# A change to a kernel

A Trainium2 kernel in raw Bass. Each change is traced through the code before it is run; then its result is given, and at the end why.

## The inputs

The reference program's inputs, by name, type and shape:

~~~text
L0_attn_x: float32 [2, 2048, 128]
L0_attn_wq1: float32 [64, 64]
L0_attn_bq1: float32 [64]
L0_attn_wk1: float32 [64, 64]
L0_attn_bk1: float32 [64]
L0_attn_wv1: float32 [64, 64]
L0_attn_bv1: float32 [64]
L0_attn_wo1: float32 [64, 64]
L0_attn_bo1: float32 [64]
L0_attn_wq2: float32 [64, 64]
L0_attn_bq2: float32 [64]
L0_attn_wk2: float32 [64, 64]
L0_attn_bk2: float32 [64]
L0_attn_wv2: float32 [64, 64]
L0_attn_bv2: float32 [64]
L0_attn_wo2: float32 [64, 64]
L0_attn_bo2: float32 [64]
L0_attn_g1: float32 [64]
L0_attn_be1: float32 [64]
L0_attn_g2: float32 [64]
L0_attn_be2: float32 [64]
L0_attn_w_ff1: float32 [512, 128]
L0_attn_b_ff1: float32 [512]
L0_attn_w_ff2: float32 [128, 512]
L0_attn_b_ff2: float32 [128]
L0_attn_g_ff: float32 [128]
L0_attn_be_ff: float32 [128]
L0_ffn_wg: float32 [32, 128]
L0_ffn_w1: float32 [32, 128, 128]
L0_ffn_w2: float32 [32, 128, 128]
L0_ffn_w3: float32 [32, 128, 128]
L0_ffn_sw1: float32 [128, 128]
L0_ffn_sw2: float32 [128, 128]
L0_ffn_sw3: float32 [128, 128]
L1_attn_in_proj_w: float32 [644, 128]
L1_attn_out_proj_w: float32 [128, 256]
L1_attn_A_log: float32 [4]
L1_attn_dt_bias: float32 [4]
L1_attn_Dparam: float32 [4]
L1_attn_ln_w: float32 [256]
L1_attn_ln_b: float32 [256]
L1_attn_ni_w: float32 [128]
L1_attn_ni_b: float32 [128]
L1_attn_no_w: float32 [128]
L1_attn_no_b: float32 [128]
L1_ffn_Wp1: float32 [128, 128]
L1_ffn_bp1: float32 [128]
L1_ffn_Wp2: float32 [128, 8]
L1_ffn_bp2: float32 [8]
L1_ffn_W1: float32 [8, 128, 256]
L1_ffn_b1: float32 [8, 256]
L1_ffn_W2: float32 [8, 256, 128]
L1_ffn_b2: float32 [8, 128]
L1_ffn_Wo: float32 [128, 128]
L1_ffn_bo: float32 [128]
~~~

## The kernel

This version passes the check below. Parts that the changes do not touch are left out, as marked.

~~~python
from contextlib import ExitStack
import concourse.bass as bass
import numpy as np
from concourse import mybir
ALU = mybir.AluOpType
ACT = mybir.ActivationFunctionType
F32 = mybir.dt.float32
BF16 = mybir.dt.bfloat16
X_AX = mybir.AxisListType.X
XY_AX = mybir.AxisListType.XY
P = 128
B, S, D = 2, 2048, 128
N = B * S
NT = N // P
NB = N // 512
# ... lines 16 to 20 left out
DI, DS, NH1, HP = 256, 64, 4, 64
# ... lines 22 to 24 left out
GT = 16
# ... lines 26 to 28 left out
TCH = S // P
# ... lines 30 to 35 left out
E, NG, KTOP, GTOP = 32, 8, 4, 4
CAP = int(1.25 * N * KTOP / E)
LN4, LN9 = NB, 5 * NB
TILE_BASE = 16 * E // 4
# ... lines 40 to 46 left out
VAR = {what: n + 1 for n, what in enumerate(
# ... lines 48 to 51 left out
RING = 12
# ... lines 53 to 55 left out
    def link(self, ins):
        ins.then_inc(self.sem, 1)
        self.n += 1
        self.eng.wait_ge(self.sem, self.base + self.n)
# ... lines 60 to 80 left out
def after(eng, sem, count):
    if not isinstance(count, int) or count > 0:
        eng.wait_ge(sem, count)
def build(nc, a, out):
    x_v = a["x"].rearrange("b (t p) d -> p (b t) d", p=P)
    out_v = out.rearrange("b (t p) d -> p (b t) d", p=P)
    with ExitStack() as ctx:
# ... lines 88 to 107 left out
        PS = ctx.enter_context(nc.psum_tensor("PS", [P, 8, 512], F32))
        PTF = PS[:, 7, :]
        X = sb("X", [P, NT, D])
        ident = sb("ident", [P, P])
# ... lines 112 to 126 left out
        SG = [sb(f"SG{i}", [P, 512]) for i in range(2)]
# ... lines 128 to 148 left out
        mvx = sb("mvx", [P, NT, 2])
        stacks = sb("stacks", [P, 8 * S], BF16)
        QS = [stacks[:, i * S:(i + 1) * S] for i in range(4)]
        KS = [stacks[:, (4 + i) * S:(5 + i) * S] for i in range(4)]
        VH = [sb(f"VH{i}", [P, TCH, 32]) for i in range(4)]
        probs = sb("probs", [P, RING * 512])
        PR = [probs[:, i * 1024:(i + 1) * 1024] for i in range(4)]
        stack_f = stacks[:, :].bitcast(F32)
        gt = [probs[:, i * 1024:(i + 1) * 1024].rearrange("p (t e) -> p t e", e=E) for i in range(6)]
        beaten, rank = (stack_f[:, i * NT * NG:(i + 1) * NT * NG].rearrange("p (t g) -> p t g", g=NG) for i in range(2))
# ... lines 159 to 164 left out
        hots = [by_expert(XNT[:, k * NT * E:(k + 1) * NT * E]) for k in range(KTOP)]
        hot_t, place = (waq[:, i:i + 2, :, :].rearrange("p i t c -> p (i t c)").rearrange("p (t e) -> p t e", e=E) for i in (0, 4))
        gate_room = ews.rearrange("p e m c -> p (e m c)")
        taken, before = (gate_room[:, i:i + 512].bitcast(BF16) for i in (3 * P, 3 * P + 512))
# ... lines 169 to 171 left out
        pb = lambda n: probs[:, n * 512:(n + 1) * 512]
# ... lines 173 to 180 left out
        YS = stacks[:, :].bitcast(F32).rearrange("p (t c) -> p t c", c=DI)
        bs = [sb(f"bs{i}", [P, B, DS]) for i in range(2)]
        DT = sb("DT", [P, NT, NH1])
        dtt = sb("dtt", [P, 2, NT, NH1])
        alog = sb("alog", [P, 3, NH1])
        NIN = 2 * DI + DS + NH1 + DS
        win, wout = stack_f[:, 4096:4096 + NIN], wff[:, 0:2 * D].rearrange("p (f d) -> p f d", d=D)
        sc_aff = sb("sc_aff", [P, 3, DI])
# ... lines 189 to 193 left out
        E2 = [by_head(probs[:, 0:512]), by_head(ym_flat[:, 2560:3072])]
        CTD = [by_head(probs[:, 512:1024]), by_head(ym_flat[:, 3072:3584])]
        E2b = [by_head(wa[2 + i].rearrange("p t c -> p (t c)")[:, 0:256].bitcast(BF16)) for i in range(2)]
        XS = [probs[:, 1024:1536], probs[:, 1536:2048], SG[0][:, :], SG[1][:, :]]
        BS = [bs[0][:, :, :], bs[1][:, :, :]] + [probs[:, 4608 + i * B * DS:4608 + (i + 1) * B * DS].rearrange("p (b n) -> p b n", b=B) for i in range(2)]
        BCT = [HH[i // 2][:, i % 2 * 2 * P:(i % 2 + 1) * 2 * P] for i in range(4)]
        RB = [heads(probs[:, 2048 + i * 512:2560 + i * 512].bitcast(BF16)) for i in range(2)]
        DMb = [ym_flat[:, 1024 + i * 512:1536 + i * 512].bitcast(BF16).rearrange("p (i t) -> p i t", t=P) for i in range(2)]
        BD = [heads(t) for t in (probs[:, 3072:3584], ym_flat[:, 2048:2560])]
        ldc = sb("ldc", [P, B, NH1])
        HS = sb("HS", [P, NH1, HP])
        hst2 = sb("hst2", [P, NH1, HP])
# ... lines 206 to 222 left out
        GP = 4
        GROUPS1 = NT // (2 * GP)
        wff_rest = wff[:, 5 * D:8 * D]
        bnA, bnB = (wff_rest[:, i * 12 * GP:(i + 1) * 12 * GP].rearrange("p (t c) -> p t c", c=6) for i in range(2))
        mvA, mvB = ([wff_rest[:, 24 * GP + (2 * n + i) * 4 * GP:24 * GP + (2 * n + i + 1) * 4 * GP].rearrange("p (t c) -> p t c", c=2) for i in range(2)] for n in range(2))
        OE = SG
        mxp = sb("mxp", [P, TCH, 2])
        nmx = sb("nmx", [P, 2, TCH])
        spl = sb("spl", [P, 2, 2 * P // TCH, TCH // 2], BF16)
        mT = [sb(f"mT{i}", [P, P], BF16) for i in range(2)]
# ... lines 233 to 240 stand in the diff
        hsb = sb("hsb", [2 * TCH, P])
        dve_chain, pool_chain = sem("dve_chain"), sem("pool_chain")
        ch = Chain(nc.vector, dve_chain)
        id_ld, c0_ld, c_ld = sem("id_ld"), sem("c0_ld"), sem("c_ld")
        ones_set = sem("ones_set")
        xz_ld = [sem(f"xz_ld{i}") for i in range(4)]
        var_ready, std_ready = sem("var_ready"), sem("std_ready")
# ... lines 248 to 250 left out
        nrm_ready, xc_ready = sem("nrm_ready"), sem("xc_ready")
        h_state, h_out = sem("h_state"), sem("h_out")
        qk_ready, v_ready, v_out, part0, rest, part1, part2, part2k = (
            sem(n) for n in ("qk_ready", "v_ready", "v_out", "part0", "rest", "part1", "part2", "part2k"))
# ... lines 255 to 263 left out
        at_sum, r_ready, y_ready, yT_ready, yT_out, f_ready, f_out, ff_ready, at_free = (
            sem(n) for n in ("at_sum", "r_ready", "y_ready", "yT_ready", "yT_out",
# ... lines 266 to 273 left out
         bd_ready, bd_out) = (sem(n) for n in ("xnn_ready", "xnnT_ready",
         "xnnT_out", "bct_ready", "bct_out", "bct_st", "zx_ready", "zx_out", "bd_ready", "bd_out"))
        zx_st = [sem("zx_st0"), sem("zx_st1")]
        b_st = [sem("b_st0"), sem("b_st1")]
        exp_in, exp_out = sem("exp_in"), sem("exp_out")
        tile_ld = [sem(f"tile_ld{i}") for i in range(4)]
# ... lines 280 to 285 stand in the diff
        g_hc = probs[:, 0:GT * DI].rearrange("p (t c) -> p t c", c=DI)
        g_y = YM.rearrange("p t c -> p (t c)")[0:B, :]
        g_b, g_c = HH[0][:, 0:GT], HH[0][:, GT:2 * GT]
        g_dec = HH[1][:, 0:GT * NH1].rearrange("p (t h) -> p t h", h=NH1)
        g_h = wa[5].rearrange("p t c -> p (t c)")[:, 0:DI].rearrange("p (h q) -> p h q", h=NH1)
        flag_set, lda_st, g_ld, g_dec_done, g_hc_done, g_mm, g_y_out, g_st = (
            sem(n) for n in ("flag_set", "lda_st", "g_ld", "g_dec_done", "g_hc_done", "g_mm", "g_y_out",
                             "g_st"))
# ... lines 294 to 302 left out
        fh_ready, fh_out, rt_ready, rt_out, fo_ready, gin_ready, g_ready, fin_ready = (
            sem(n) for n in ("fh_ready", "fh_out", "rt_ready", "rt_out", "fo_ready", "gin_ready", "g_ready", "fin_ready"))
        TRI = cst[:, P + 2:2 * P + 2]
        BELOW = cst[:, 2 * P + 2 + B:3 * P + 2 + B]
        rows_of = lambda b: slice(b * DS, (b + 1) * DS)
# ... lines 308 to 332 left out
        hz, hs = vp_[:, 0:512], vp_[0:2 * TCH, 512:512 + S]
# ... lines 334 to 343 left out
        def parts_of(w):
            return waq16[:, w * 3072:(w + 1) * 3072] if w < 2 else stacks[:, S + (w - 2) * 3072:S + (w - 1) * 3072]
# ... lines 346 to 351 left out
        def aff(i):
            return affine[:, i, :].unsqueeze(1).broadcast_to([P, TB, P])
# ... lines 354 to 356 left out
        def load_tokens(sp, e):
            sp.dma_start(xe_in[e % 4], xe_d[e * CAP:(e + 1) * CAP, :].rearrange("(t p) d -> p t d", p=P)).then_inc(tile_ld[e % 4], 16)
        @block.sync
        def _(sp):
            def hold(sem_, count):
                after(sp, sem_, count)
                if not isinstance(count, int):
                    sp.sem_inc(passed, 1)
            def load_x(i):
                half = slice(2 * TB * i, 2 * TB * (i + 1))
                sp.dma_start(X[:, half, :], x_v[:, half, :]).then_inc(xz_ld[i], 16)
            load_x(0)
            sp.dma_start(ident[:, :], a["ident"]).then_inc(id_ld, 16)
# ... lines 370 to 393 left out
            def load_first():
                hold(qkl_st, 16 * NB // 2)
                for o in (0, 64):
                    row = o
                    for r in range(3):
                        n = 3 - r
                        sp.dma_start(QS[0][row:row + n * DK, :], ql_d[r, 0:DK, 0:S].unsqueeze(0).broadcast_to([n, DK, S])).then_inc(qk_ld[0], 16)
                        sp.dma_start(KS[0][row:row + n * DK, :], kl_d[0:n, 0:DK, 0:S]).then_inc(qk_ld[0], 16)
# ... lines 402 to 408 left out
            def load_unit(u, g, b, w):
                hold(pv_done, TCH * (u - 3))
                for o in (0, 64):
                    row = o
                    for r in range(3):
                        n = 3 - r
                        q_src = ql_d[r, bass.ds(g * DK, DK), b * S:(b + 1) * S].unsqueeze(0).broadcast_to([n, DK, S])
                        sp.dma_start(QS[w][row:row + n * DK, :], q_src).then_inc(qk_ld[w], 16)
                        k_src = kl_d[0:n, bass.ds(g * DK, DK), b * S:(b + 1) * S]
                        sp.dma_start(KS[w][row:row + n * DK, :], k_src).then_inc(qk_ld[w], 16)
                        row += n * DK
            def store_half(u, g, b, half):
                hold(o_evac, 2 * u + half + 1)
                for jg in range(4):
                    col = b * S + half * 1024 + (jg % 2) * 512
# ... lines 424 to 426 left out
            def load_max(u, w, half, trip):
# ... lines 428 to 434 left out
                for o in (0, 64):
                    sp.dma_start(QS[w][o + KROWS:o + KROWS + 3, S // 2 * half:S // 2 * (half + 1)], mT[half][0:3 * TCH // 2, :]).then_inc(m_ld[w], 16)
# ... lines 437 to 442 left out
            def load_late():
# ... lines 444 to 449 left out
                sp.dma_start(sc_aff[:, :, :], a["sc_aff"].partition_broadcast(P)).then_inc(c_ld, 16)
            def group(k, last=False, clear=False):
                for w in range(4):
                    if clear:
                        for i in range(2):
                            sp.dma_start(xe_z[:, bass.ds(zn * (8 * k + 2 * w + i), zn), :], zt[:, :].unsqueeze(1).broadcast_to([P, zn, 2 * D])).then_inc(zero_st, 16)
# ... lines 456 to 467 left out
                    if last and w == 2:
                        for i in range(2):
                            hold(sc_st[i], 64 * NT // 2)
# ... lines 471 to 487 left out
            def load_attn(j):
                c = slice(j * 512, (j + 1) * 512)
                for i in range(2):
                    sp.dma_start(AT[j % 2][i], o_d[i, :, 0:DK, c]).then_inc(at_ld[j % 2], 16)
                sp.dma_start(AT[j % 2][2], rl_d[:, c].unsqueeze(1).broadcast_to([G, DK, 512])).then_inc(at_ld[j % 2], 16)
                sp.dma_start(AT[j % 2][3], xct_d[:, c]).then_inc(at_ld[j % 2], 16)
# ... lines 494 to 499 stand in the diff
                for b in range(B):
                    sp.dma_start(BCT[w][rows_of(b), 0:P], tview(bt_d)[:, b, :]).then_inc(tile_ld[w], 16)
                    sp.dma_start(BCT[w][rows_of(b), P:2 * P], tview(ct_d)[:, b, :]).then_inc(tile_ld[w], 16)
                sp.dma_start(BS[w], bview(b_d)).then_inc(tile_ld[w], 16)
                sp.dma_start(XS[w].rearrange("p (b n) -> p b n", b=B), bview(xs_d)).then_inc(tile_ld[w], 16)
            def store_proj(j):
# ... lines 506 to 519 left out
                for t in range(TB):
                    tok = slice((TB * j + t) * P, (TB * j + t + 1) * P)
                    hold(zx_out, 2 * (TB * j + t) + 2)
                    sp.dma_start(zs_d[tok, :], ZX[t][:, 0:DI]).then_inc(zx_st[t % 2], 16)
                    sp.dma_start(xs_d[tok, :], ZX[t][:, DI:2 * DI]).then_inc(zx_st[t % 2], 16)
# ... lines 525 to 556 left out
            for w in range(2):
                hold(zx_st[w], 32 * NT // 2)
            for c in range(2, TCH):
                load_chunk(c)
            xg = xs_d.rearrange("(t p) c -> p t c", p=P)
# ... lines 562 to 569 stand in the diff
            hold(hs_done, TCH)
            hold(flag_set, 1)
            with sp.If(sp.value_load(flag[:, :], min_val=0, max_val=1) > 0):
                sp.dma_start(lda_d.rearrange("(t p) h -> p t h", p=P), DT[:, :, :]).then_inc(lda_st, 16)
                hold(lda_st, 16)
                def clip_io(k):
                    hold(g_hc_done, k)
                    hold(g_mm, 2 * k)
                    for b in range(B):
                        tok = bass.ds(k * GT + b * S, GT)
                        rows_ = slice(b * DS, (b + 1) * DS)
                        sp.dma_start(g_x[rows_], xs_d[tok, :].partition_broadcast(DS)).then_inc(g_ld, 16)
                        sp.dma_start(g_b[rows_], bt_d[:, tok]).then_inc(g_ld, 16)
                        sp.dma_start(g_c[rows_], ct_d[:, tok]).then_inc(g_ld, 16)
                        sp.dma_start(g_dec[rows_], lda_d[tok, :].partition_broadcast(DS)).then_inc(g_ld, 16)
                    hold(g_y_out, 2 * k + 2)
                    for b in range(B):
# ... lines 587 to 601 stand in the diff
                sp.dma_start(out_v[:, j * TB:(j + 1) * TB, :], X[:, j * TB:(j + 1) * TB, :]).then_inc(out_st, 16)
            hold(out_st, 16 * NB)
        @block.vector
        def _(v):
            link = ch.link
            link(v.memset(spl[:, :, :, :], 0.0))
            def stats_x(j):
                if j % 2 == 0:
                    v.wait_ge(xz_ld[j // 2], 16)
                for t in range(TB):
                    ins = v.bn_stats(bns[:, t, :], X[:, TB * j + t, :])
# ... lines 613 to 617 left out
                v.tensor_scalar(var, var, EPS, None, ALU.add).then_inc(var_ready, 1)
# ... lines 619 to 623 left out
            def norm_x(j):
                for t in range(TB * j, TB * (j + 1)):
                    ins = v.tensor_scalar(S0[:, t, :], X[:, t, :], mvx[:, t, 1:2], mvx[:, t, 0:1], ALU.mult, ALU.add)
# ... lines 627 to 637 left out
            def remainder(j):
# ... lines 639 to 642 left out
                after(v, part2, j - 1)
                after(v, part2k, min(j - 1, NB // 2))
                for n, (left, parts) in enumerate(((QREST, QPARTS), (KREST, KPARTS))):
                    ins = v.scalar_tensor_tensor(left[w], PS[:, 4 + 2 * w + n, :], bcol[:, n:n + 1], part(parts, 0, j % 4), ALU.add, ALU.subtract)
# ... lines 647 to 655 left out
            tok = lambda col: col.unsqueeze(2).broadcast_to([P, NT, E])
# ... lines 657 to 660 left out
            link(v.tensor_reduce(s0, SC, X_AX, ALU.add))
# ... lines 662 to 667 left out
            for d in range(1, NG):
                first, second = slice(0, NG - d), slice(d, NG)
                link(v.tensor_tensor(beaten[:, :, first], GM[:, :, first], GM[:, :, second], ALU.is_ge))
                link(v.tensor_tensor(rank[:, :, second], rank[:, :, second], beaten[:, :, first], ALU.add))
                link(v.tensor_tensor(rank[:, :, first], rank[:, :, first], beaten[:, :, first], ALU.subtract))
            remainder(0)
            link(v.tensor_tensor(rank, rank, io[:, 0:NG].unsqueeze(1).broadcast_to([P, NT, NG]), ALU.subtract))
            link(v.tensor_scalar(rank, rank, GTOP - 0.5 - (NG - 1) + 64.0, 4.0, ALU.is_lt, ALU.mult))
            link(v.tensor_scalar(rank, rank, -2.0, None, ALU.add))
            keep = flat(rank).unsqueeze(2).broadcast_to([P, NT * NG, E // NG])
# ... lines 678 to 680 left out
            for j in range(2, NB):
                if j < NB // 2 + 2:
                    third(j - 2)
                if j in (NB - 3, NB - 2):
                    for t in range(NT // 2 * (j - NB + 3), NT // 2 * (j - NB + 4)):
# ... lines 686 to 688 left out
            for t in range(NT):
                ins = v.max_index(place8[:, t, :], top8[:, t, :], M[:, t, :])
            ins.then_inc(part2k, 1)
            def negated(uu, half):
                tiles = slice(TCH // 2 * half, TCH // 2 * (half + 1))
                v.wait_ge(mx_done, CHUNKS * uu + CHUNKS // 2 * (half + 1))
                after(v, spl_ready, 2 * uu + half - 1)
                v.tensor_reduce(nmx[:, 0, tiles], mxp[:, tiles, :], X_AX, ALU.max, negate=True).then_inc(nmx_ready, 1)
# ... lines 697 to 730 left out
            def stats(src, groups, bn, agg):
# ... lines 732 to 736 left out
                ins.then_inc(var_ready, 1)
# ... lines 738 to 759 left out
            def ff_apply(j):
                link(apply(("ff", j), lambda t: wa[1][:, t, :], ff, TB, mvf))
                link(v.tensor_tensor(wa[1][:, :, :], wa[1][:, :, :], aff(0), ALU.mult))
                v.tensor_tensor(S0[:, TB * j:TB * j + TB, :], wa[1][:, :, :], aff(1), ALU.add).then_inc(at_free, 1)
# ... lines 764 to 772 left out
            def add_gated(j):
# ... lines 774 to 777 left out
                v.tensor_tensor(X[:, blk, :], X[:, blk, :], YM[:, blk, :], ALU.add).then_inc(x1_done, 1)
# ... lines 779 to 781 left out
            def x1_factors(j):
# ... lines 783 to 788 left out
                v.tensor_tensor(var_n, var_n, inv, ALU.mult).then_inc(var_ready, 1)
            def xn1_factors(j):
# ... lines 791 to 793 left out
                v.tensor_tensor(fac[:, j % 2, 3:5, :], fac[:, j % 2, 0:2, :], inv_n.unsqueeze(1).broadcast_to([P, 2, TB]), ALU.mult).then_inc(fac_ready, 1)
# ... lines 795 to 835 left out
            link(v.tensor_reduce(r_, q1, X_AX, ALU.add))
# ... lines 837 to 840 left out
            link(v.tensor_tensor(q2, q2, io1[:, :].unsqueeze(1).broadcast_to([1, B, E1]), ALU.mult))
            link(v.tensor_reduce(n_, q2, X_AX, ALU.min))
            v.tensor_scalar(n_, n_, float(P), float(64 * P), ALU.mult, ALU.add).then_inc(oh_ready, 1)
            link(v.tensor_scalar(d0, d0, 0.0, None, ALU.max))
            v.wait_ge(exp_out, 4)
            link(v.tensor_tensor(d0, d0, d2, ALU.add))
# ... lines 847 to 850 left out
            def spread_decays(c):
                after(v, la_ready, c)
                link(v.tensor_copy(ldc[:, :, :].unsqueeze(2), ldt[:, :, c:c + 1, :]))
                v.tensor_tensor(lb, TRI.unsqueeze(1).broadcast_to([P, B * NH1, P]),
                                ldc.rearrange("p b h -> p (b h)").unsqueeze(2).broadcast_to([P, B * NH1, P]), ALU.mult).then_inc(lb_set, 1)
            def chunk_operands(c):
# ... lines 857 to 860 left out
                v.tensor_tensor(DM, DE, TRI.unsqueeze(1).broadcast_to([P, B * NH1, P]), ALU.mult).then_inc(dm_done, 1)
                v.wait_ge(tile_ld[c % 4], TILE_BASE + 96 * (c // 4 + 1))
                for b in range(B):
                    bb = BS[c % 4][:, b, :].unsqueeze(1).broadcast_to([P, NH1, DS])
                    v.tensor_tensor(BD[w][:, b, :, :], DE[:, b * NH1:(b + 1) * NH1, P - 1:P].broadcast_to([P, NH1, DS]), bb, ALU.mult)
                v.wait_ge(dm_done, c + 1)
                v.wait_ge(gg_set, 2 * c + 2)
                for b in range(B):
                    gg = PS[:, 2, b * P:P + b * P].unsqueeze(1).broadcast_to([P, NH1, P])
                    v.tensor_tensor(MM[w][:, b * NH1:(b + 1) * NH1, :], DM[:, b * NH1:(b + 1) * NH1, :], gg, ALU.mult)
                v.wait_ge(el_done, c + 1)
                cc = BCT[c % 4][:, P:2 * P].unsqueeze(1).broadcast_to([P, NH1, P])
                v.tensor_tensor(CTD[w], E2[w], cc, ALU.mult).then_inc(ops_ready, 1)
            def chunk_state(c):
                link(v.tensor_tensor(hst2[:, :, :], HS[:, :, :], E2[c % 2][:, :, P - 1:P].broadcast_to([P, NH1, HP]), ALU.mult))
                v.wait_ge(y_out, c + 1)
                v.tensor_tensor(HS[:, :, :], hst2[:, :, :], PS[:, 3, DI:2 * DI].rearrange("p (i n) -> p i n", n=HP), ALU.add).then_inc(hs_done, 1)
                v.wait_ge(c_done, c + 1)
                for b in range(B):
                    v.wait_ge(vr_out, 2 * c + b + 1)
                    ins = v.tensor_reduce(MXV[:, b, c:c + 1, :], PS[:, 5 + b, :].rearrange("p (i n) -> p i n", n=HP).unsqueeze(1), X_AX, ALU.max)
# ... lines 882 to 885 left out
            for f in range(2):
                ins = v.scalar_tensor_tensor(wout_n[:, f, :], PS[:, 3, 0:D], -1.0 / DI, wout_n[:, f, :], ALU.mult, ALU.add)
# ... lines 888 to 890 left out
            v.tensor_tensor(rows1[:, :], PS[:, 6, 0:B], BASE.broadcast_to([P, B]), ALU.add).then_inc(rows_done, 1)
# ... lines 892 to 905 left out
            with v.If(v.value_load(flag[:, :], min_val=0, max_val=1) > 0):
                cchain = Chain(v, clip_chain)
                cchain.link(v.memset(g_h, 0.0))
                def clip_steps(k):
# ... lines 910 to 912 left out
                    for t in range(GT):
                        cchain.link(v.tensor_tensor(g_h, g_h, g_dec[:, t, :].unsqueeze(2).broadcast_to([P, NH1, HP]), ALU.mult))
                        hflat = g_h.rearrange("p h q -> p (h q)")
                        cchain.link(v.scalar_tensor_tensor(hflat, g_x[:, t, :], g_b[:, t:t + 1], hflat, ALU.mult, ALU.add))
                        cchain.link(v.tensor_scalar(hflat, hflat, HMAX, -HMAX, ALU.min, ALU.max))
                        ins = v.tensor_scalar(g_hc[:, t, :], hflat, g_c[:, t:t + 1], None, ALU.mult)
                        if t == GT - 1:
                            ins.then_inc(g_hc_done, 1)
                            v.wait_ge(g_hc_done, k + 1)
# ... lines 922 to 939 stand in the diff
            def moments(mv_, bn_):
                for t in range(2 * GP):
                    ins = v.bn_aggr(mv_[:, t, :], bn_[:, t, :])
                link(ins)
                v.tensor_scalar(mv_[:, :, 1:2], mv_[:, :, 1:2], EPS, None, ALU.add).then_inc(var_ready, 1)
            def inverse(mv_, count):
                v.wait_ge(std_ready, LN9 + count)
                link(v.reciprocal(mv_[:, :, 1:2], mv_[:, :, 1:2]))
            def projected(s):
                ma, o8 = mvA[s % 2], S2[:, 2 * GP * s:2 * GP * (s + 1), :]
                inverse(ma, ROOT[("a", s)])
                v.wait_ge(pr_ready, GP * (s + 1))
                for t in range(2 * GP):
                    ins = v.scalar_tensor_tensor(o8[:, t, :], PS[:, 2 + t // 4, t % 4 * D:(t % 4 + 1) * D], ma[:, t, 1:2], skew, ALU.mult, ALU.add)
                link(ins)
                link(v.tensor_scalar(o8, o8, HMAX, -HMAX, ALU.min, ALU.max))
                for t in range(2 * GP):
                    ins = v.bn_stats(bnB[:, t, :], o8[:, t, :])
# ... lines 958 to 963 left out
            def normed(s):
                mb, o8 = mvB[s % 2], S2[:, 2 * GP * s:2 * GP * (s + 1), :]
                inverse(mb, ROOT[("b", s)])
                for t in range(2 * GP):
                    ins = v.tensor_scalar(o8[:, t, :], o8[:, t, :], mb[:, t, 0:1], mb[:, t, 1:2], ALU.subtract, ALU.mult)
                link(ins)
            def finish(j):
# ... lines 971 to 973 left out
                v.tensor_tensor(xb, xb, o4, ALU.add).then_inc(fin_ready, 1)
# ... lines 975 to 979 left out
            def gate_in(j):
                v.wait_ge(fo_ready, j + 1)
                xn = f_(XN2[:, TB * j:TB * (j + 1), :])
                v.scalar_tensor_tensor(xn, PS[:, 7, :], 0.3, xn, ALU.mult, ALU.add).then_inc(gin_ready, 1)
            for s in range(GROUPS1 + 2):
                if 0 <= s - 2 < GROUPS1 - 1:
                    factors_b(s - 2)
                if s < GROUPS1:
                    for i in range(GP):
# ... lines 989 to 994 left out
                    moments(mvA[s % 2], bnA)
# ... lines 996 to 1007 left out
        def _(act):
            def root_x(j):
                act.wait_ge(var_ready, j + 1)
# ... lines 1011 to 1118 left out
            def root(what, dst, src):
                act.wait_ge(var_ready, NORM[what])
                act.activation(dst, src, ACT.Sqrt, bias=EPS_COL).then_inc(std_ready, 1)
            def attn_turned(j):
                act.wait_ge(yT_ready, j + 1)
# ... lines 1124 to 1139 left out
            def norm_x1(j):
                act.wait_ge(var_ready, NORM["xn1", j])
# ... lines 1142 to 1162 left out
            def b_dt_out(j):
                act.wait_ge(bd_ready, j + 1)
                tiles = PS[:, 4, 0:TB * (DS + NH1)].rearrange("p (t c) -> p t c", t=TB)
# ... lines 1166 to 1168 left out
                act.activation(DT[:, TB * j:TB * j + TB, :], tiles[:, :, DS:DS + NH1], ACT.Copy).then_inc(bd_out, 1)
            def z_x_out(j, half):
                for t in (2 * half, 2 * half + 1):
# ... lines 1172 to 1175 left out
                    act.activation(ZX[t][:, 0:DI], bank[:, 0:DI], ACT.Silu).then_inc(zx_out, 1)
                    act.activation(ZX[t][:, DI:2 * DI], bank[:, DI:2 * DI], ACT.Copy).then_inc(zx_out, 1)
# ... lines 1178 to 1244 left out
            def chunk_exps(c):
# ... lines 1246 to 1254 left out
                act.wait_ge(tile_ld[c % 4], TILE_BASE + 96 * (c // 4 + 1))
                act.activation(RB[w][:, :, :, 0:HP], XS[c % 4].rearrange("p (b h n) -> p b h n", b=B, h=NH1), ACT.Square)
                for b in range(B):
                    act.activation(RB[w][:, b, :, HP:P], BS[c % 4][:, b, :].unsqueeze(1).broadcast_to([P, NH1, DS]), ACT.Square)
# ... lines 1259 to 1261 left out
            def chunk_out(c):
                act.wait_ge(yc_ready, c + 1)
                act.activation(YS.rearrange("p (b c) n -> p b c n", b=B)[:, :, c:c + 1, :],
                               PS[:, 3:5, 0:DI].unsqueeze(2), ACT.Copy).then_inc(y_out, 1)
# ... lines 1266 to 1274 left out
            with act.If(act.value_load(flag[:, :], min_val=0, max_val=1) > 0):
                def clip_out(k):
                    act.wait_ge(g_ld, 8 * 16 * (k + 1))
                    act.activation(HH[1][:, 0:GT * NH1], HH[1][:, 0:GT * NH1], ACT.Exp).then_inc(g_dec_done, 1)
                    for i in range(2):
                        act.wait_ge(g_mm, 2 * k + i + 1)
                        if i == 0:
                            after(act, g_st, 16 * B * k)
                        act.activation(g_y[:, i * 2048:(i + 1) * 2048], PS[0:B, 0:4, :].rearrange("p a c -> p (a c)"), ACT.Copy).then_inc(g_y_out, 1)
                repeat(act, S // GT, clip_out)
            def turned_out(k):
                act.wait_ge(yT_ready, NB + k + 1)
                after(act, pr_ready, k - GP + 1)
                act.activation(YTG[k % GP], PS[:, k % 2, :], ACT.Copy).then_inc(yT_out, 1)
# ... lines 1289 to 1301 left out
            def root(mv_, count):
                act.wait_ge(var_ready, LN9 + count)
                act.activation(mv_[:, :, 1:2], mv_[:, :, 1:2], ACT.Sqrt).then_inc(std_ready, 1)
            def norm_b(s):
                mb = mvB[s % 2]
                act.wait_ge(fac_ready, 2 + NB + s + 1)
                for t in range(2 * GP):
                    o = S2[:, 2 * GP * s + t, :]
                    ins = act.activation(o, o, ACT.Identity, scale=mb[:, t, 1:2], bias=mb[:, t, 0:1])
                    if t % TB == TB - 1:
                        ins.then_inc(xnn_ready, 1)
            act.wait_ge(fw_ld, 16 * B)
            for s in range(GROUPS1 + 1):
                if s < GROUPS1:
                    hidden(2 * s)
                    turned_out(GP * s)
                    turned_out(GP * s + 1)
                    routed(2 * s)
                    hidden(2 * s + 1)
                    turned_out(GP * s + 2)
                    turned_out(GP * s + 3)
# ... lines 1323 to 1336 left out
        def _(pool):
# ... lines 1338 to 1345 left out
            for j in range(NB):
                pool.wait_ge(xnT_out, j + 1)
                pool.tensor_copy(XC[0:DH, j * 512:(j + 1) * 512], XNT[0:DH, j * 512:(j + 1) * 512]).then_inc(xc_ready, 1)
            for j in range(NB):
# ... lines 1350 to 1352 left out
                pool.tensor_tensor(part(QPARTS, 2, j % 4), QREST[j % 2], part(QPARTS, 1, j % 4), ALU.subtract).then_inc(part2, 1)
# ... lines 1354 to 1359 left out
            def stage_rows(t, i, count, src, dst):
                pool.tensor_copy(rows_s[i][:, :].unsqueeze(1), ROWI[:, bass.ds(t, 1), :]).then_inc(staged, 1)
# ... lines 1362 to 1365 left out
            def largest(uu, half):
                tiles = slice(TCH // 2 * half, TCH // 2 * (half + 1))
                first, second = nmx[:, 0, tiles], nmx[:, 1, tiles]
# ... lines 1369 to 1374 left out
            def values(u):
                w, g = u % 4, u // 2
                after(pool, pv_done, TCH * (u - 3))
                pool.tensor_tensor(VH[w][:, :, 0:DK], VP[:, (w % 2) * TCH:(w % 2 + 1) * TCH, g * DK:(g + 1) * DK],
                                   bvb[:, g * DK:(g + 1) * DK].unsqueeze(1).broadcast_to([P, TCH, DK]), ALU.add).then_inc(vh_ready, 1)
            def scatter(u):
                uses = u - UNITS // 2
                for i in range(2):
                    t = 2 * uses + i
                    after(pool, sc_st[i], 64 * uses)
                    stage_rows(t, i, 2 * t + 2, S0[:, t:t + 1, :], xn_s[i][:, :].unsqueeze(1))
# ... lines 1386 to 1393 left out
            tokens = lambda col: col.unsqueeze(2).broadcast_to([P, NT, E])
            numbers = io[:, :].unsqueeze(1).broadcast_to([P, NT, E])
            def begin_rows():
# ... lines 1397 to 1402 left out
                rlink(pool.tensor_scalar(EK[:, :, :], EK[:, :, :], -64.0, None, ALU.add))
            def chosen(k):
                rlink(pool.tensor_tensor(hot_t, numbers, EK[:, :, k:k + 1].broadcast_to([P, NT, E]), ALU.subtract))
                rlink(pool.tensor_scalar(hots[k], hot_t, 0.0, None, ALU.is_equal))
            def chosen_any():
                rlink(pool.tensor_tensor(hot_t, hots[0], hots[1], ALU.add))
                rlink(pool.tensor_tensor(hot_t, hot_t, hots[2], ALU.add))
                rlink(pool.tensor_tensor(taken.rearrange("p (t e) -> p t e", e=E), hot_t, hots[3], ALU.add))
                rlink(pool.memset(before[:, 0:E], 0.0))
            def counted(half):
                for t in range(1 + 15 * half, 16 + 16 * half):
                    rlink(pool.tensor_tensor(before[:, t * E:(t + 1) * E], before[:, (t - 1) * E:t * E], taken[:, (t - 1) * E:t * E], ALU.add))
                if half == 1:
                    pool.sem_inc(cum_done, 1)
            def fold(src, into):
                n = E // 2
                while n > 1:
                    rlink(pool.tensor_tensor(hot_t[:, :, 0:n], src[:, :, 0:n], src[:, :, n:2 * n], ALU.add))
                    src, n = hot_t, n // 2
                rlink(pool.tensor_tensor(into, hot_t[:, :, 0:1], hot_t[:, :, 1:2], ALU.add))
# ... lines 1423 to 1427 left out
            def end_rows():
                kept_k, base, row = hot_t[:, :, 0:KTOP], hot_t[:, :, KTOP:2 * KTOP], ROW[:, :, :]
                total = gs[:, 0, :].unsqueeze(2)
                rlink(pool.tensor_tensor(total, WK[:, :, 0:1], WK[:, :, 1:2], ALU.add))
                for k in range(2, KTOP):
                    rlink(pool.tensor_tensor(total, total, WK[:, :, k:k + 1], ALU.add))
                rlink(pool.tensor_scalar(total, total, 1e-9, None, ALU.add))
                rlink(pool.tensor_scalar(kept_k, row, CAP + 0.5, None, ALU.is_lt))
                rlink(pool.tensor_tensor(WK[:, :, :], WK[:, :, :], kept_k, ALU.mult))
                rlink(pool.tensor_scalar(base, EK[:, :, :], float(CAP), float(64 * CAP - 1 - E * CAP), ALU.mult, ALU.add))
                rlink(pool.tensor_tensor(row, row, base, ALU.add))
                rlink(pool.tensor_tensor(row, row, kept_k, ALU.mult))
                rlink(pool.tensor_scalar(row, row, float(E * CAP), None, ALU.add))
# ... lines 1441 to 1477 left out
            for i in range(2):
                pool.wait_ge(sc_st[i], 64 * NT // 2)
                pool.wait_ge(oes_st[i], 16 * E // 2)
            pool.wait_ge(vh_ready, UNITS)
            for t in range(NT):
                if t % TB == 0:
                    after(pool, y_sum, t // TB - 1)
                for n in range(KTOP):
                    pool.indirect_dma_start(GB[:, t % (2 * TB), n, :], None, oe_d, bass.IndirectOffsetOnAxis(ROWI[:, t, n:n + 1], 0),
                                            bounds_check=E * CAP, oob_is_err=False).then_inc(ga_ld[t // TB % 2], 16)
            pool.wait_ge(rows_done, 2)
            for b in range(B):
# ... lines 1490 to 1495 stand in the diff
                pool.wait_ge(g_ready, j + 1)
                plink(pool.tensor_tensor(shift, xn, aff(3), ALU.mult))
                plink(pool.tensor_tensor(xn, xn, aff(2), ALU.mult))
                pool.tensor_tensor(xb, xb, shift, ALU.add).then_inc(product, 1)
        @block.tensor
        def _(pe):
            pe.wait_ge(id_ld, 32)
            def turn(j):
# ... lines 1504 to 1508 left out
                for t in range(TB):
                    mm = pe.transpose(PS[:, j % 2, t * P:(t + 1) * P], S0[:, TB * j + t, :], ident[:, :])
# ... lines 1511 to 1540 left out
            def qk(j):
                x = XC[:, j * 512:(j + 1) * 512]
                pe.wait_ge(h_out, min(j + 2, TCH // TB))
                pe.wait_ge(xc_ready, j + 1)
# ... lines 1545 to 1657 left out
            def turn_tokens(e, w, trip):
                pe.wait_ge(tile_ld[w], 16 * (trip + 1))
# ... lines 1660 to 1692 left out
            cols = lambda t: slice(t * P, (t + 1) * P)
            each = lambda row: row.unsqueeze(1).broadcast_to([1, TB, P])
            def residual(j):
# ... lines 1696 to 1699 left out
                pe.matmul(PS[:, 0, :], ident[:, :], f[3], start=False, stop=True).then_inc(rT_ready, 1)
# ... lines 1701 to 1705 left out
            def turn_y(j):
# ... lines 1707 to 1709 left out
                mm.then_inc(yT_ready, 1)
# ... lines 1711 to 1749 left out
            def router_in():
                pe.wait_ge(xnT_out, 2 * NB)
                pe.wait_ge(f_out, 4 * NB)
                pe.matmul(PS[:, 2, 256:256 + B], wp[:, 0:P], XNT.rearrange("p (b s) -> p b s", b=B)[:, :, S - 1], start=True, stop=True).then_inc(a1_ready, 1)
# ... lines 1754 to 1767 left out
            def z_x(j, half):
                for t in (2 * half, 2 * half + 1):
# ... lines 1770 to 1773 left out
                    pe.matmul(PS[:, 5 - t % 2, :], PJ[j][:, cols(t)], win[:, 0:2 * DI], start=True, stop=True).then_inc(zx_ready, 1)
# ... lines 1775 to 1822 left out
            pairs = [(b, h, (b * NH1 + h) * HP) for b in range(B) for h in range(NH1)]
            def turned(c, b):
                if b == 0:
                    pe.wait_ge(tile_ld[c % 4], TILE_BASE + 96 * (c // 4 + 1))
# ... lines 1827 to 1839 left out
            def chunk_products(c):
                w, x = c % 2, XS[c % 4]
# ... lines 1842 to 1844 left out
                after(pe, y_out, c)
                after(pe, hs_done, c)
                for h in range(NH1):
                    for b in range(B):
                        n = (b * NH1 + h) * HP
                        pe.matmul(PS[rows_of(b), 3, DI + h * HP:DI + (h + 1) * HP], BD[w][:, b, h, :], x[:, n:n + HP], start=True, stop=True)
                for b, h, n in pairs:
                    pe.matmul(PS[:, 3 + b, h * HP:(h + 1) * HP], MM[w][:, b * NH1 + h, :], x[:, n:n + HP], start=(h == 0), stop=False)
                for h in range(NH1):
                    for b in range(B):
                        mm = pe.matmul(PS[:, 3 + b, h * HP:(h + 1) * HP], CTD[w][rows_of(b), h, :], HS[rows_of(b), h, :], start=False, stop=(h == NH1 - 1))
# ... lines 1856 to 1863 left out
                for b, h, n in pairs:
                    r = slice(b * DS, b * DS + 1)
# ... lines 1866 to 1872 left out
            pe.wait_ge(zx_out, 2 * NT)
# ... lines 1874 to 1878 left out
            pe.wait_ge(y_out, TCH)
# ... lines 1880 to 1882 left out
            with pe.If(pe.value_load(flag[:, :], min_val=0, max_val=1) > 0):
                def clip_mm(k):
                    pe.wait_ge(g_hc_done, k + 1)
# ... lines 1886 to 1890 left out
                        mm.then_inc(g_mm, 1)
                repeat(pe, S // GT, clip_mm)
                pe.wait_ge(g_y_out, 2 * S // GT)
            def turned_gate(k):
                s, i = k // GP, k % GP
# ... lines 1896 to 1902 stand in the diff
                for i in range(GP):
                    pe.wait_ge(yT_out, NB + GP * s + i + 1)
                    for t in range(2):
                        c = (i % 2 * 2 + t) * D
                        for f in range(2):
# ... lines 1908 to 1927 left out
            for s in range(GROUPS1):
                hidden(2 * s)
                turned_gate(GP * s)
                turned_gate(GP * s + 1)
# ... lines 1932 to 1935 left out
                turned_gate(GP * s + 2)
                turned_gate(GP * s + 3)
# ... lines 1938 to 1941 left out
def holt_constants():
# ... lines 1943 to 1953 left out
    tiles = [np.eye(2)]
    for _ in range(TCH):
        tiles.append(pw[P] @ tiles[-1])
    states = np.zeros((P, TCH, TCH, 2))
    for i in range(TCH):
        for t in range(i + 1, TCH):
            states[:, i, t, :] = end @ tiles[t - 1 - i].T
    for t in range(TCH):
        states[0, 0, t, :] += tiles[t][:, 0]
# ... lines 1963 to 1967 left out
def layout(x):
# ... lines 1969 to 1979 left out
    d = {
        "x": g("L0_attn_x"),
        "ident": np.eye(P, dtype=f),
# ... lines 1983 to 2023 left out
~~~

## The check

Each version is built for the chip and then run in the instruction-level simulator with its race detector on. The run must end, and the outputs must be finite and agree with the reference within bounds. A version can fail by a data race, a semaphore race, a deadlock, NaN or inf, wrong values, a read of memory that it has not written, or a refusal by the build. The simulator fills memory that was never written with NaN and refuses most reads of bytes that still belong to an earlier tile.

## Change 1, to the kernel above

~~~diff
--- before.py
+++ after.py
@@ -233,8 +233,9 @@
         vp_flat = VP.rearrange("p t c -> p (t c)")
         kept = [t.rearrange("p t c -> p (t c)") for t in VH] + [probs[:, 4864 + i * 512:5376 + i * 512] for i in range(2)]
         kept += [vp_flat[:, 0:512], vp_flat[:, 512:1024]]
-        XG = [[kept[2 * i] for i in range(GP)], [probs[:, 2 * i * 512:(2 * i + 1) * 512] for i in range(GP)]]
-        ZG = [[kept[2 * i + 1] for i in range(GP)], [probs[:, (2 * i + 1) * 512:(2 * i + 2) * 512] for i in range(GP)]]
+        XD = [kept[0], kept[2]]
+        ZG = [[kept[2 * i + 1] for i in range(GP)], [probs[:, (2 * i + 1) * 512:(2 * i + 2) * 512] for i in range(GP)],
+              [probs[:, 2 * i * 512:(2 * i + 1) * 512] for i in range(GP)], [kept[2 * i] for i in range(GP)]]
         YTG = [wa[i].rearrange("p t c -> p (t c)") for i in range(GP)]
         RT = [wa[4], wa[5]]
         HF = [HH, SG]
@@ -280,6 +281,8 @@
         lb_set, la_ready, gg_set, d_done, el_done, dm_done, opb_ready, vr_out, ops_ready, c_done, y_out, hs_done = (
             sem(n) for n in ("lb_set", "la_ready", "gg_set", "d_done", "el_done", "dm_done", "opb_ready", "vr_out", "ops_ready", "c_done", "y_out", "hs_done"))
         bnd_read, yc_ready = sem("bnd_read"), sem("yc_ready")
+        xd_done, XD_BASE = part2, NB
+        xd_made, XM_BASE = xc_ready, NB
         okv = sb("okv", [P, 1])
         flag = sb("flag", [1, 1], mybir.dt.int32)
         g_x = VP.rearrange("p t c -> p (t c)").rearrange("p (t c) -> p t c", c=DI)
@@ -494,6 +497,8 @@
             def load_chunk(c):
                 w = c % 4
                 hold(c_done, c - 3)
+                if c >= 4:
+                    hold(xd_done, XD_BASE + c - 3)
                 tok = slice(c * P, (c + 1) * P)
                 bview = lambda d: d.rearrange("(b s) n -> s b n", b=B)[tok]
                 tview = lambda d: d.rearrange("n (b s) -> n b s", b=B)[:, :, tok]
@@ -562,8 +567,7 @@
             zg = zs_d.rearrange("(t p) c -> p t c", p=P)
             def load_pair(s, i):
                 k = GP * s + i
-                sp.dma_start(XG[s % 2][i].rearrange("p (t c) -> p t c", t=2), xg[:, 2 * k:2 * k + 2, :]).then_inc(xz_ld[i], 16)
-                sp.dma_start(ZG[s % 2][i].rearrange("p (t c) -> p t c", t=2), zg[:, 2 * k:2 * k + 2, :]).then_inc(xz_ld[i], 16)
+                sp.dma_start(ZG[s][i].rearrange("p (t c) -> p t c", t=2), zg[:, 2 * k:2 * k + 2, :]).then_inc(xz_ld[i], 16)
             hold(pv_done, TCH * UNITS)
             for i in range(GP - 1):
                 load_pair(0, i)
@@ -587,15 +591,19 @@
                         sp.dma_start(y_d[bass.ds(k * GT + b * S, GT), :].rearrange("t c -> (t c)").unsqueeze(0), g_y[b:b + 1, :]).then_inc(g_st, 16)
                 repeat(sp, S // GT, clip_io)
                 hold(g_st, 16 * B * S // GT)
+                hold(xd_done, XD_BASE + TCH)
                 sp.dma_start(YS, y_d.rearrange("(t p) c -> p t c", p=P)).then_inc(g_st, 16)
-                hold(g_st, 16 * B * S // GT + 16)
+                for half in range(2):
+                    hold(g_hc_done, S // GT + half)
+                    hold(g_st, 16 * B * S // GT + 16 + 16 * half)
+                    sp.dma_start(g_x, xg[:, NT // 2 * half:NT // 2 * (half + 1), :]).then_inc(g_st, 16)
+                hold(g_st, 16 * B * S // GT + 48)
+                hold(g_hc_done, S // GT + 2)
+            hold(xd_done, XD_BASE + TCH)
             load_pair(0, GP - 1)
             for s in range(1, GROUPS1):
                 for i in range(GP):
-                    hold(xz_ld[i], 32 * s + 16)
-                    if s >= 2:
-                        hold(yT_ready, NB + GP * (s - 2) + i + 1)
-                        hold(var_ready, LN9 + VAR[("a", s - 2)])
+                    hold(xz_ld[i], 16 * s + 16)
                     load_pair(s, i)
             for j in range(NB):
                 hold(fin_ready, j + 1)
@@ -922,18 +930,21 @@
                         else:
                             cchain.link(ins)
                 repeat(v, S // GT, clip_steps, cchain)
-                v.wait_ge(g_st, 16 * B * S // GT + 16)
+                for half in range(2):
+                    v.wait_ge(g_st, 16 * B * S // GT + 32 + 16 * half)
+                    tiles = slice(NT // 2 * half, NT // 2 * (half + 1))
+                    for h in range(NH1):
+                        cols = slice(h * HP, (h + 1) * HP)
+                        ins = v.scalar_tensor_tensor(YS[:, tiles, cols], g_x[:, :, cols], sc_aff[:, 0, h * HP:h * HP + 1], YS[:, tiles, cols], ALU.mult, ALU.add)
+                    ins.then_inc(g_hc_done, 1)
+                v.wait_ge(g_hc_done, S // GT + 2)
             def gated(s, i):
                 k = GP * s + i
-                v.wait_ge(xz_ld[i], 32 * (s + 1) + 16)
-                x4 = XG[s % 2][i].rearrange("p (t h n) -> p t h n", t=2, h=NH1)
-                y4 = YS[:, 2 * k:2 * k + 2, :].rearrange("p t (h n) -> p t h n", h=NH1)
-                for h in range(NH1):
-                    ins = v.scalar_tensor_tensor(x4[:, :, h, :], x4[:, :, h, :], sc_aff[:, 0, h * HP:h * HP + 1], y4[:, :, h, :], ALU.mult, ALU.add)
-                link(ins)
-                link(v.tensor_tensor(XG[s % 2][i], XG[s % 2][i], ZG[s % 2][i], ALU.mult))
+                v.wait_ge(xz_ld[i], 16 * (s + 1) + 16)
+                v.wait_ge(xd_done, XD_BASE + 2 * k % TCH + 2)
+                link(v.tensor_tensor(ZG[s][i], ZG[s][i], YS[:, 2 * k:2 * k + 2, :].rearrange("p t n -> p (t n)"), ALU.mult))
                 for t in range(2):
-                    ins = v.bn_stats(bnA[:, 2 * i + t, :], XG[s % 2][i][:, t * DI:(t + 1) * DI])
+                    ins = v.bn_stats(bnA[:, 2 * i + t, :], ZG[s][i][:, t * DI:(t + 1) * DI])
                     if t == 0:
                         ins.then_inc(yl_ready, 1)
                 return ins
@@ -1490,6 +1501,16 @@
                 pool.indirect_dma_start(SW1[b], None, a["ew1"], bass.IndirectOffsetOnAxis(rows1[:, b:b + 1], 0),
                                         bounds_check=E1 * P - 1, oob_is_err=False).then_inc(fw_ld, 16)
             pool.wait_ge(c_ld, 16 * (NCONST + NCONST1 + 1))
+            for c in range(TCH):
+                xd, w = XD[c % 2], c % 4
+                pool.wait_ge(tile_ld[w], TILE_BASE + 96 * (c // 4 + 1))
+                after(pool, xd_done, XD_BASE + c - 1 if c >= 2 else 0)
+                pool.tensor_tensor(xd.rearrange("p (b n) -> p b n", b=B), XS[w].rearrange("p (b n) -> p b n", b=B),
+                                   sc_aff[:, 0, :].unsqueeze(1).broadcast_to([P, B, DI]), ALU.mult).then_inc(xd_made, 1)
+                pool.wait_ge(xd_made, XM_BASE + c + 1)
+                pool.wait_ge(y_out, c + 1)
+                yc = YS.rearrange("p (b c) n -> p b c n", b=B)[:, :, c, :]
+                pool.tensor_tensor(yc, yc, xd.rearrange("p (b n) -> p b n", b=B), ALU.add).then_inc(xd_done, 1)
             for j in range(NB):
                 xn, xb = XN2[:, TB * j:TB * (j + 1), :], X[:, TB * j:TB * (j + 1), :]
                 shift = tiles4(vp_flat[:, 1024 + j % 2 * 512:1536 + j % 2 * 512])
@@ -1896,7 +1917,7 @@
                 pe.wait_ge(yl_ready, k + 1)
                 after(pe, yT_out, NB + k - 1 if k >= 2 else 0)
                 for n in range(4):
-                    mm = pe.transpose(PS[:, k % 2, n * P:(n + 1) * P], XG[s % 2][i][:, n * P:(n + 1) * P], ident[:, :])
+                    mm = pe.transpose(PS[:, k % 2, n * P:(n + 1) * P], ZG[s][i][:, n * P:(n + 1) * P], ident[:, :])
                 mm.then_inc(yT_ready, 1)
             def project(s):
                 after(pe, var_ready, LN9 + VAR[("b", s - 1)] if s else 0)
~~~

### Trace

1. Hunks in order.
 - Names: `XG` goes. `XD = [kept[0], kept[2]]` (VH[0], VH[2]). `ZG` becomes four groups of four over VH, probs and vp_flat.
 - Semaphores: `xd_done` = `part2` from NB, `xd_made` = `xc_ready` from NB.
 - `load_chunk`: for c >= 4 a hold on `xd_done`.
 - `load_pair`: one DMA, 16 on `xz_ld[i]`.
 - SP after the clip block: two g_x loads on `g_st`, holds on `g_hc_done` and `xd_done`. The reuse holds on yT_ready and var_ready go.
 - Vector: D·x added in two halves inside the clip branch. `gated` becomes one multiply of ZG by YS.
 - Pool: 16 trips, `XS[w]*D -> xd`, then `YS += xd`.
 - PE: the transpose reads ZG.

2. Constants: NB = 8, NT = 32, TCH = 16, GP = 4, GROUPS1 = 32/8 = 4, so `ZG[s]` for s = 0..3 exists.
 - ZG[0]: VH1, VH3, probs 5376:5888, vp 512:1024.
 - ZG[1]: probs 512:1024, 1536:2048, 2560:3072, 3584:4096.
 - ZG[2]: probs 0:512, 1024:1536, 2048:2560, 3072:3584.
 - ZG[3]: VH0, VH2, probs 4864:5376, vp 0:512.
 probs has 6144 columns, and BS[3] ends at 4864. All sixteen are distinct, so dropping the reuse holds costs nothing.

3. Do the borrowed semaphores start at NB? The printed Pool loop `for j in range(NB)` increments `xc_ready` once a trip, giving 8, and the next increments `part2` once a trip, giving 8. Pool is the incrementer in both. Vector's waits `after(v, part2, j - 1)` and PE's `xc_ready, j + 1` need at most 8. Later increments only raise the values.

4. xz_ld counts: `load_x` gives 16 each. Group s adds 16, so after s it stands at 16(s+2). `gated` waits `16 * (s + 1) + 16`: 32 at s = 0 and 80 at s = 3. For s >= 1 SP holds 16s+16 before issuing group s, so no two groups' increments are in flight on one semaphore.

5. tile_ld on Pool: a chunk issues 2·2 + 2 = 6 DMAs, 96. Trip c = 0 waits TILE_BASE+96, c = 4 waits +192, c = 15 waits +384. Chunk c+4 is loaded only after xd_done reaches NB+c+1, so XS[w] is not overwritten under Pool. xd slots: c = 2 waits NB+1 and c = 15 waits NB+14, which is chunk 13's add. Mult to add goes through `xd_made` NB+c+1, the wait the Trainium skill's GPSIMD page asks for across cores.

6. Can the Pool loop start in time, or is there a cycle? SP's load of chunk 4 needs Pool's chunk 0, and Pool first passes `rows_done, 2`. One increment is vector's `rows1` line, printed after `chunk_state`'s definition and before lines 892 to 905. Whether the scan's loop lies in 882-885 or in 892-905 is left out. The wout_n and rows1 reads use PSUM banks 3 and 6, which the printed z_x code leaves alone (it uses 4 and 5), so rows1 before the scan is consistent. If it were after, the version would deadlock; nothing printed shows that. The `c_ld` wait on Pool covers sc_aff, whose load is in `load_late`; SP's printed code after the `load_chunk` loop has no call of it, so it is called earlier.

7. YS: chunk_out writes rows (b, c), then y_out. Pool waits y_out c+1 and adds in place. ACT's next chunk goes to other columns. `gated` reads tiles 2k, 2k+1: chunks 2k%16 and +1, waiting NB + 2k%16 + 2. For k = 0 this is NB+2, k = 7 NB+16, k = 8 NB+2 (b = 1, same chunks). Correct data.

8. XD before the scan: VH[0] and VH[2] were read by the attention's PE work. Pool writes them after chunk 0's load, whose XS[0] sits in PR[1] of probs and so already needs attention finished. The exact place of `load_chunk(0)` is left out. ZG[3] goes over XD after `hold(xd_done, XD_BASE + TCH)`.

9. Clip branch counts: base G = 16·2·128. YS load gives G+16. Half 0 loads g_x to G+32; vector waits G+32, then g_hc_done 129; SP holds 129 and loads to G+48; vector waits it, then 130. No cycle. In this branch vector writes `g_hc`, probs 0:4096, which covers XS[0] and XS[1]; is that held behind Pool's chunks 12 and 13? `hold(xd_done, XD_BASE + TCH)` comes only after the repeat, and vector's branch has no such wait. That is unordered, but only when flag is set; its value is not known here.

10. The same question on the ordinary path: who next overwrites the bytes Pool reads? `XS = [probs 1024:1536, probs 1536:2048, SG[0], SG[1]]`. The probs halves are rewritten by ZG[2][1] and ZG[1][1], behind xd_done NB+16. SG is also `HF = [HH, SG]`, the hidden layer of the last phase. ACT runs `hidden(2 * s)`, `turned_out(GP * s)`, `turned_out(GP * s + 1)`, `routed(2 * s)`, `hidden(2 * s + 1)`. Two HF buffers and the alternating calls put hidden(1) in SG; the body, lines 1289 to 1301, is left out.

11. What orders hidden(1) behind Pool's reads of SG for chunks 14 and 15?
 - turned_out(1) waits yT_ready NB+2, from turned_gate(1), which waits yl_ready 2, from gated(0, 1).
 - gated(0, 1), k = 1, waits xz_ld[1] 32 and xd_done NB+4. load_pair(0, 1) is issued with no hold on xd_done.
 - So hidden(1) is known to follow chunks 0 to 3 only.
 - gated(0, 3) does imply NB+16, because load_pair(0, 3) follows that hold, but turned_out(3) comes after hidden(1) on ACT.
 - `act.wait_ge(fw_ld, 16 * B)` counts gathers Pool issued before the loop.
 - PE's hidden(1) sits between turned_gate(1) and turned_gate(2), or at worst not behind anything more of Pool's.
 Omitted waits could not name the new counts, since those lines are unchanged.

12. Can timing hide it? Pool's chunk 14 multiply needs only its tile and xd_done NB+13, so in practice it may run before the scan ends. No semaphore carries this to ACT, and the detector looks for ordering. By the Trainium skill the engines run in parallel and synchronise only through semaphores.

13. Operands: Pool uses only SBUF (XS, sc_aff, YS, xd), as it cannot reach PSUM. The multiply and YS views are 3-D. Vector's ZG·YS multiply is [P, 512] in SBUF. PE transposes [P, 128] slices of ZG. The in-place multiply is linked before bn_stats, whose increment on yl_ready comes after it. These close.

14. Weighing: counts, slots and shapes agree. The fault met first on the ordinary path is Pool's read of SG for chunks 14 and 15 against ACT's hidden(1) write. It rests on the HF alternation, with g_hc against XS[0] and XS[1] as a second case under the flag. A deadlock through rows_done remains possible but unshown. The forecast is a data race.

Verdict before the run: it fails with a data race (chance of passing: 32 in 100).

### Result

The version failed with a data race.

~~~text
RaceCondition: Single-core race (core 0)
WRITE(SG0) without proper synchronization with prior op READ(SG0) which is Pool instruction #761, but this WRITE is only synchronized with Pool instructions through #756.
Prior Instruction I-14706 :  PL TensorTensor wait:S[part2]>=21 out=[dt.float32@VH0_set:[[512, 128], [1, 512]]] in=[dt.float32@SG0_set:[[512, 128], [1, 512]], dt.float32@sc_aff_set:[[768, 128], [0, 2], [1, 256]]] op=AluOpType.mult  update:S[xc_ready]++1
Current Instruction I-12534 : ACT Activation wait:S[fh_ready]>=3 out=[dt.float32@SG0_set:[[512, 128], [1, 512]]] in=[dt.float32@PS_set+2048:[[4096, 128], [1, 512]], dt.float32@ews_set+512:[[1536, 128], [1, 1]], 1, 0] func=ActivationFunctionType.Gelu  update:S[fh_out]++1
~~~

## Trying a fix

Steps 10 and 11 found it: Pool's `part2` wait for 21 is NB + 14 - 1, chunk 14's multiply reading SG0; ACT's Gelu waits only `fh_ready` 3. ACT needs `xd_made` XM_BASE + TCH before `hidden`. Step 9's `g_hc` case needs that wait on vector.

~~~diff
--- before.py
+++ after.py
@@ -914,4 +914,5 @@
             with v.If(v.value_load(flag[:, :], min_val=0, max_val=1) > 0):
                 cchain = Chain(v, clip_chain)
+                v.wait_ge(xd_made, XM_BASE + TCH)
                 cchain.link(v.memset(g_h, 0.0))
                 def clip_steps(k):
@@ -1323,4 +1324,5 @@
                         ins.then_inc(xnn_ready, 1)
             act.wait_ge(fw_ld, 16 * B)
+            act.wait_ge(xd_made, XM_BASE + TCH)
             for s in range(GROUPS1 + 1):
                 if s < GROUPS1:
~~~

Count 24 on `xd_made` comes after all sixteen multiplies, so it covers the reads of SG0 and SG1 and, under the flag, those of `probs`. It should not deadlock: Pool's remaining loop needs chunk loads that SP issues before its branch and `y_out` increments that ACT likely issues before its own. The main risk is a second race on another reused buffer, hidden so far because the run stopped here. Chance of passing: 83 in 100.

The patched version passed the check.

The pass confirms the ACT wait, which cures the race; the patched version was not run on a chip. It gives up overlap: `hidden(0)` uses HH, yet now follows all sixteen multiplies. The vector wait was not tested alone, and no message shows the flag branch ran. "waits only `fh_ready` 3" fits that instruction; earlier waits on ACT's queue already cover Pool up to #756. The forecast's ACT order rests partly on left-out lines.

## Why change 1 failed

The rule comes from the overview page of the Trainium skill: engines run in parallel and unsynchronised access is a real hazard.

Before the change no printed Pool instruction read XS. ACT's own Square reads come before ACT's `opb_ready` increment, which PE waits for ahead of the `c_done` that ACT waits for, and PE's matmul reads precede PE's later hidden work, so the same write was likely safe.

On a chip a late Pool would multiply Gelu output as x (not run).

The trace in hindsight. The forecast was right. Steps 10 and 11 decided it: SG is also the hidden buffer, and nothing tied `hidden(1)` to chunks 14 and 15.

Step 11 is false in "follow chunks 0 to 3 only" and "issued with no hold on xd_done". SP issues `load_pair(0, 1)` after `load_chunk(15)`, which held NB+12, so the order reaches chunk 11's add.

Step 1 is false in placing the two g_x loads and the holds on `g_hc_done` after the clip block: the diff has them inside SP's `If` branch, and only the second `hold(xd_done, XD_BASE + TCH)` comes after it.

Step 12's "needs only its tile and xd_done NB+13" omits chunk 13's earlier `pool.wait_ge(y_out, c + 1)`, 14, on the same queue.

Step 10 inferred `hidden(1)` in SG with its body left out; the message shows the Gelu write of SG0 at `fh_ready` 3, which fits, but does not name the call. The pass settles step 6's deadlock doubt. Step 9's doubt about g_hc against XS rests partly on left-out lines. The patched version orders the two, but no run showed that race.

To carry over. When a change gives another engine a new reader of a buffer that a later phase reuses, find the last trip of that reader which a wait on the later writer's engine covers, following waits passed on through other queues. Trips beyond it that read the reused bytes must be covered by a wait as well.
